# A change to a kernel

A Trainium2 kernel in raw Bass. Each change is traced through the code before it is run; then its result is given, and at the end why.

## The inputs

From the reference program:

~~~python
kernel_name = 'mk_decoder_preln_d1_seqx_r8_20c5a9'
~~~

The reference program's inputs, by name, type and shape:

~~~text
x: float32 [8, 128, 128]
ctx_1024: float32 [8, 128, 128]
L0_attn_Wq: float32 [128, 128]
L0_attn_Wk: float32 [128, 128]
L0_attn_Wv: float32 [128, 128]
L0_attn_Wo: float32 [128, 128]
L0_attn_log_c: float32 []
L0_attn_log_beta: float32 []
L0_xattn_igate_kernel: float32 [384, 4]
L0_xattn_igate_bias: float32 [4]
L0_xattn_fgate_kernel: float32 [384, 4]
L0_xattn_fgate_bias: float32 [4]
L0_xattn_outnorm_scale: float32 [128]
L0_ffn_router_w: float32 [8, 128]
L0_ffn_gate_w: float32 [8, 128, 256]
L0_ffn_gate_b: float32 [8, 256]
L0_ffn_up_w: float32 [8, 128, 256]
L0_ffn_up_b: float32 [8, 256]
L0_ffn_down_w: float32 [8, 256, 128]
L0_ffn_down_b: float32 [8, 128]
~~~

## The kernel

This version passes the check below. Parts that the changes do not touch are left out, as marked.

~~~python
import numpy as np
import concourse.bass as bass
from concourse import mybir
from contextlib import ExitStack
B, S, D = 8, 128, 128
NT = B * S
H, DH = 16, 8
XH, XD = 4, 32
E, F, FC = 8, 256, 2
CB = 4
NCH = B // CB
CT = CB * S
PB = 2
NP = B // PB
PT_ = PB * S
AFTER = {13: [("front", 0)], 14: [("front", 1)], 15: [("front", 2)], 16: [("front", 3)], 17: [("front", 4)],
         18: [("rows", 0)], 19: [("rows", 1)]}
HALF = S // 2
NU = 2 * B
UW = 768
SLOTS = 8
LN_EPS, ATT_EPS, HEAD_EPS = 1e-5, 1e-8, 1e-6
FAR = 1e30
C_ID = 0
C_BLK = 128
C_CM = 256
C_NSEL = 320
C_COL = C_NSEL + XH
(K_ONE, K_C, K_G1, K_G2, K_M3, K_M36, K_EPS, K_SEPS, K_R8, K_HALF, K_1, K_HEPS, K_EPSB) = range(13)
C_IOTA = C_COL + 16
C_TOT = C_IOTA + CB * E
B_ID = 0
B_SEL = 128
B_SEL2 = B_SEL + 8
B_MASK = B_SEL2 + 2 * S
B_SLOT = B_MASK + S
B_TOT = B_SLOT + 4
LN_SHIFT = float(np.exp(2 * (0.693 - 0.25)))
def constants():
# ... lines 40 to 61 left out
    c[:, C_IOTA:] = np.tile(np.arange(E), CB)[None, :]
# ... lines 63 to 74 left out
def head_rows():
    p = np.arange(128)
    return (8 * (p // 32 % 2) + 2 * (p % 4) + p // 64) * DH + p // 4 % DH
def stack_rows():
    r = np.zeros((128, 4, PT_), np.float32)
    row = np.arange(128)
    r[(row // DH % SLOTS == 6) & (row % DH >= 3) & (row % DH < 6)] = 1.0
    return r.astype(mybir.dt.np(mybir.dt.bfloat16))
def decoder_layer(nc, x, ctx, ctx_t, wq_t, wk_t, wv_t, wo_t, log_c, log_beta, ig_k, ig_b, fg_k, fg_b,
# ... lines 84 to 87 left out
    ALU, ACT, AX = mybir.AluOpType, mybir.ActivationFunctionType, mybir.AxisListType
    es = ExitStack()
    with es:
        def sb(name, shape, dt=fp32):
            return es.enter_context(nc.sbuf_tensor(name, shape, dt))
        def over(old, shape, dt=fp32, at=0):
            n = int(np.prod(shape[1:]))
            axes = " ".join("abcd"[:len(shape) - 1])
            flat = old[0:shape[0], at:at + n]
            flat = flat if dt == fp32 else flat.bitcast(dt)
            return flat.rearrange(f"p ({axes}) -> p {axes}", **dict(zip("abcd", shape[1:])))
        def sem(name):
            return es.enter_context(nc.semaphore(name))
        q_dram = nc.dram_tensor("q_split", [NP, 4, SLOTS, DH, 4, PT_], bf16, kind="Internal").ap()
        k_dram = nc.dram_tensor("k_split", [NP, SLOTS, 2, 2, DH, 4, PT_], bf16, kind="Internal").ap()
        n_dram = nc.dram_tensor("n_split", [NP, 2, 2, DH, 4, PT_], bf16, kind="Internal").ap()
# ... lines 104 to 130 left out
        mv = sb("mv", [128, 2, CB, 2])
        rs = sb("rs", [128, 2, 5, CB])
# ... lines 133 to 190 left out
        hst = over(dist_mem, [128, 8, CB * XH], at=6 * NT + 640)
# ... lines 192 to 205 left out
        P1 = es.enter_context(nc.psum_tensor("P1", [128, 2, 512], fp32))
        P2 = es.enter_context(nc.psum_tensor("P2", [128, 2, 512], fp32))
        P3 = es.enter_context(nc.psum_tensor("P3", [128, 2, 512], fp32))
        PO = es.enter_context(nc.psum_tensor("PO", [128, 512], fp32))
        PM = es.enter_context(nc.psum_tensor("PM", [128, 512], fp32))
# ... lines 211 to 222 left out
        sm = {n: sem(n) for n in names}
# ... lines 224 to 228 left out
            def __init__(self, i, k):
                self.i, self.k = i, k
            def __add__(self, d):
                return At(self.i, self.k + d)
            def __sub__(self, d):
                return At(self.i, self.k - d)
            def there(self):
                return self.i is not None or 0 <= self.k < NU
            def n(self, more=0):
                v = self.k + more
                if self.i is None:
                    return v if v > 0 else None
                assert v > 0, "a wait on a register stays above zero"
                return self.i * 4 + v
            def batch(self, more=0):
                v = 2 * (self.k // 4) + (self.k % 2) + more
                if self.i is None:
                    return v
                assert v > 0, "a wait on a register stays above zero"
                return self.i * 2 + v
            def ends_batch(self):
                return self.k % 4 >= 2 and self.there()
        def wait(eng, name, n):
            if n is None or (isinstance(n, int) and n <= 0):
                return
            eng.wait_ge(sm[name], n)
        def pass_waits(eng):
            eng.sem_inc(sm["passed"], 1)
        def steps(eng, step, first, last, lo, hi, after):
            for s in range(first, lo):
                step(At(None, s))
            with eng.Fori(0, (hi - lo + 1) // 4) as i:
                for j in range(4):
                    step(At(i, lo + j))
            for s in range(hi + 1, NU + 5):
                if s <= last:
                    step(At(None, s))
                after(s)
        def linker(eng, name):
            count = [0]
            def link(ins):
                count[0] += 1
                ins.then_inc(sm[name], 1)
                eng.wait_ge(sm[name], count[0])
            return link
        NO = {(k, c): 2 * k + c for k in range(3) for c in range(NCH)}
        def chunk(t, c):
            return t[:, c * CB:(c + 1) * CB, :]
        def tok(t, c, b=None):
            return t[:, c * CT:(c + 1) * CT] if b is None else t[:, c * CT + b * S:c * CT + (b + 1) * S]
        def wide(t, *shape):
            return t.broadcast_to(list(shape))
        def load_stack(sp, bp, k):
            n = bass.ds(bp, 1)
            for j in range(2):
                r = slice(j * HALF, (j + 1) * HALF)
                q = q_dram[n, 2 * j + k].rearrange("a s d g (m t) -> (a s d) (g m) t", t=HALF)
                sp.dma_start(sq_[k][r, :, j, :], q).then_inc(stack_in[k], 16)
                sp.dma_start(sk_[k][r, :, :], k_dram[n, :, j, k].rearrange("a s d g t -> (a s) d (g t)")).then_inc(stack_in[k], 16)
                last = slice(j * HALF + HALF - DH, (j + 1) * HALF)
                sp.dma_start(sn_[k][last, :, :], n_dram[n, j, k].rearrange("a d g t -> (a d) (g t)")).then_inc(stack_in[k], 16)
        def load_values(sp, bp, k):
            sp.dma_start(v_st[k][:, :, :], vab[:, bass.ds(bp * PB, PB), k, :]).then_inc(sm[f"v{k}_in"], 16)
        def front_banks(c):
            return (P1[:, 0, :], P1[:, 1, :]) if c == 0 else (P3[:, 0, :], P3[:, 1, :])
        def exp_bank(m):
            return (P1 if m < CB else P3)[:, m % 2, :]
        def cross_bank(m):
            return (PO, PM)[m % 2][:, :] if m < CB else P1[:, m % 2, :]
        def back_banks(c):
            return (PM[:, :], PO[:, :]) if c == 0 else (P3[:, 0, :], P3[:, 1, :])
        @block.sync
        def _(sp):
# ... lines 302 to 324 left out
            sp.wait_ge(sm["stack0"], 32)
            for c in range(NCH):
                sp.wait_ge(sm["split_done"], c + 1)
                sp.wait_ge(sm["low_done"], 2 * c + 2)
# ... lines 329 to 354 left out
            def next_stack(bp, k):
                sp.wait_ge(sm["d2_full"], bp * 4 + (2 * k - 2))
                sp.wait_ge(sm["n1_full"], bp * 4 + (2 * k - 2))
                load_stack(sp, bp, k)
            def next_values(bp, k):
                sp.wait_ge(sm["pv_done"], bp * 4 + (2 * k - 2))
                load_values(sp, bp, k)
            for k in range(2):
                next_stack(1, k)
            with sp.Fori(2, NP) as bp:
                for k in range(2):
                    next_stack(bp, k)
                    next_values(bp - 1, k)
            for k in range(2):
                next_values(NP - 1, k)
            for c in range(NCH):
                sp.wait_ge(sm["y_done"], E * (c + 1))
                sp.dma_start(out.rearrange("b s d -> s b d")[:, c * CB:(c + 1) * CB, :],
                             chunk(acc, c)).then_inc(sm["out_done"], 16)
            sp.wait_ge(sm["out_done"], 16 * NCH)
        @block.gpsimd
        def _(pool):
            link = linker(pool, "chain_p")
            pool.memset(eps_col[:, :], LN_EPS)
            pool.memset(wg_raw[:, :, :], 0.0).then_inc(sm["init_done"], 1)
            link(pool.memset(vab[:, :, :, :], 0.0))
# ... lines 381 to 388 left out
            pool.wait_ge(sm["cb_in"], 16)
            for c in range(NCH):
                pool.tensor_copy(split[c][:, 0, 7, :], cb[:, B_SLOT:B_SLOT + 1].to_broadcast([128, CT]))
                pool.tensor_copy(split[c][:, 1, 6, :], cb[:, B_SLOT + 1:B_SLOT + 2].to_broadcast([128, CT]))
            for c in range(NCH):
                for s in range(2):
                    pool.wait_ge(sm["split_c"], 2 * c + s + 1)
# ... lines 396 to 399 left out
            def step(s):
                g = s - 1
                if g.there():
                    wait(pool, "dist_done", g.n(1))
                    for i in range(2):
# ... lines 405 to 407 left out
                        cm = cf[:, C_CM:C_CM + HALF].unsqueeze(1).broadcast_to([128, 2, HALF])
                        pool.tensor_tensor(wideq, wideq, cm, ALU.add)
                        last = pool.tensor_tensor(near, near, cm, ALU.add)
                    last.then_inc(sm["causal_done"], 1)
                g = s + 1
                if g.there():
                    wait(pool, "e2_done", g.n(1))
                    wait(pool, "dist_done", g.n(-1))
                    pass_waits(pool)
                    pool.tensor_scalar(m_gt[:, g.k % 2, :], e2[:, g.k % 2, :], 4.0 - ATT_EPS, None,
                                       ALU.is_gt).then_inc(sm["gt_done"], 1)
            def zeros(s):
                if s == 5:
                    for n in range(NP):
                        pool.wait_ge(stored[n], 96)
                    pool.memset(arow[:, :], 0.0)
                    pool.memset(w1_mem[:, :], 0.0)
                    pool.memset(xblk[0][:, :, :, :], 0.0).then_inc(sm["xblk0"], 1)
            for s in range(-1, 7):
                step(At(None, s))
                zeros(s)
            with pool.Fori(0, 2) as i:
                for j in range(4):
                    step(At(i, 7 + j))
            for s in range(15, NU + 1):
                step(At(None, s))
            pool.memset(xblk[1][:, :, :, :], 0.0).then_inc(sm["xblk0"], 1)
            pool.wait_ge(sm["ctx_in"], 32)
            pool.tensor_copy(ctx1[:, :, :, 0:XD], ctx_sb[:, :, :].rearrange("p b (h d) -> p b h d", h=XH)).then_inc(sm["par_a"], 1)
            pool.wait_ge(sm["exp_in"], 48)
            def prepare(z, e, slot):
                w = wgu[:, bass.ds(e, 1), :, :].rearrange("p a g f -> p (a g f)")
                hi = whi[:, slot].rearrange("p g f -> p (g f)")
                lo = wlo[:, slot].rearrange("p g f -> p (g f)")
                if not isinstance(z, int) or z >= 2:
                    pool.wait_ge(sm["gu_full"], z * 2 - 2)
                pool.tensor_copy(hi, w).then_inc(sm["whi_done"], 1)
                pool.wait_ge(sm["whi_done"], z + 1)
                pass_waits(pool)
                pool.tensor_tensor(lo, w, hi, ALU.subtract).then_inc(sm["w_ready"], 1)
            prepare(0, 0, 0)
            prepare(1, 1, 1)
            with pool.Fori(1, E // 2) as i:
                for j in range(2):
                    prepare(i * 2 + j, i * 2 + j, j)
            with pool.Fori(0, E // 2) as i:
                for j in range(2):
                    prepare(i * 2 + (E + j), i * 2 + j, j)
        @block.scalar
        def _(act):
            link = linker(act, "chain_a")
            A = act.activation
            act.preload_act_table_set("natural_log_exp_and_others")
            def parameters():
                act.wait_ge(sm["cf_in"], 16)
                act.wait_ge(sm["par_in"], 32)
                link(A(par_w[:, 0, :], par[:, :], ACT.Abs))
                link(A(par_w[:, 1, :], par_w[:, 0, :], ACT.Exp, scale=-1.0))
                A(par_w[:, 2, :], par_w[:, 1, :], ACT.Ln, bias=col(K_1)).then_inc(sm["par_ln"], 1)
            def rstd_start(n, var, eps, done, before, store):
                act.wait_ge(sm[before], n)
                link(A(store[0], var, ACT.Ln, bias=eps))
                A(store[1], store[0], ACT.Exp, scale=-0.5).then_inc(sm[done], 1)
            def norm_rstd(n):
                wait(act, "xn_done", CB * (n - 1))
                rstd_start(CB * (n + 1), mv[:, n % 2, :, 1], eps_col[:, :], "r0_done", "mv_done",
                           (rs[:, n % 2, 0, :], rs[:, n % 2, 1, :]))
            def evacuate_xT(n, src, dst):
                act.wait_ge(sm["tr_full"], n + 1)
                A(dst, src, ACT.Copy).then_inc(sm["xT_done"], 1)
            act.wait_ge(sm["init_done"], 1)
            norm_rstd(NO[0, 0])
            parameters()
            evacuate_xT(NO[0, 0], PM[:, :], tok(xT, 0))
            norm_rstd(NO[0, 1])
            for c in range(NCH):
                wait(act, "split_b", 2 * c)
                wait(act, "nrm_full", 2 * c)
                for s in range(2):
                    act.wait_ge(sm["qk_full"], 2 * c + s + 1)
                    sign = 1.0 if s == 0 else -2.0
                    A(split[c][:, s, 0:3, :] if s == 0 else split[c][:, s, 1:6:2, :],
                      P1[:, s, :].unsqueeze(1).broadcast_to([128, 3, CT]), ACT.Copy, scale=sign)
                    A(qkf[:, s, :], P1[:, s, :], ACT.Copy, scale=sign).then_inc(sm["qkf_done"], 1)
                    A(qk_sq[:, s, :], P1[:, s, :], ACT.Square).then_inc(sm["sq_done"], 1)
                if c == 0:
                    evacuate_xT(NO[0, 1], PM[:, :], tok(xT, 1))
                act.wait_ge(sm["v_full"], c + 1)
                act.wait_ge(sm["init_done"], 2)
# ... lines 497 to 510 left out
                for s in range(2):
                    act.wait_ge(sm["nrm_full"], 2 * c + s + 1)
                    bias = {} if s == 0 else {"bias": col(K_C)}
                    A(u0[:, s, :], P2[:, s, :], ACT.Identity, scale=coef[:, :], **bias)
                    A(wn[:, s, :], P2[:, s, :], ACT.Identity, scale=coef[:, :], **bias).then_inc(sm["wn_done"], 1)
            def step(s):
                u, t = s + 1, s - 3
                p = u.k % 2
                ps1, ps2 = (P[:, :, 0:384] for P in (P1, P2))
                def row(t, w=None):
                    r = t[:, :] if w is None else t[:, w, :]
                    return r.rearrange("p (i n) -> p i n", i=2)
                if u.there():
# ... lines 524 to 560 left out
            def front(c, k):
                n = NO[1, c]
                if k == 0:
                    norm_rstd(n)
                if k == 2:
                    act.wait_ge(sm["tr_full"], n + 1)
                    A(tok(xT, c), front_banks(c)[0], ACT.Copy).then_inc(sm["xT_done"], 1)
                if k == (2 if c == 0 else 5):
                    act.wait_ge(sm["xblk0"], c + 1)
                    for h in range(XH):
# ... lines 571 to 586 left out
            def rows(m):
                act.wait_ge(sm["ex_full"], m + 1)
                wait(act, "cT_done", m - 1)
                for h in range(XH):
                    last = A(dT[:, m % 2, h, :], exp_bank(m)[:, h * S:(h + 1) * S], ACT.Exp,
                             bias=aT[:, m // CB, m % CB, h:h + 1])
                last.then_inc(sm["dT_done"], 1)
            def back(c, k):
                n = NO[2, c]
                if k == 0:
                    act.wait_ge(sm["hc_done"], c + 1)
                    A(hq[:, :, :], hc[:, :, :], ACT.Square).then_inc(sm["hq_done"], 1)
                if k == 1:
                    rstd_start(c + 1, hst[:, 2, :], col(K_HEPS), "hr_done", "hvar_done", (hst[:, 3, :], hst[:, 4, :]))
                if k == 2:
                    norm_rstd(n)
                if k == 4:
                    evacuate_xT(n, back_banks(c)[0], tok(x3T, c))
                    act.wait_ge(sm["xT_done"], n + 1)
                    A(tok(xhi, c), tok(x3T, c), ACT.Copy).then_inc(sm["xhi_done"], 1)
                if k == 5:
                    act.wait_ge(sm["re_done"], c + 1)
                    A(rt[:, 2, :, :], rt[:, 1, :, :], ACT.Exp).then_inc(sm["rexp_done"], 1)
                if k == 6:
                    act.wait_ge(sm["wT_full"], c + 1)
                    wait(act, "bias_full", c)
                    A(wtsT[:, :], back_banks(c)[0][0:E, :], ACT.Copy).then_inc(sm["wT_done"], 1)
            def silu(z, e):
                for f in range(FC):
                    n = z * 2 + (f + 1)
                    act.wait_ge(sm["gu_full"], n)
                    wait(act, "h_done", n - 2)
                    P = (P1, P2)[f]
                    pass_waits(act)
                    A(sil[:, f, :], P[:, 0, :], ACT.Silu,
                      bias=gub[:, 0, bass.ds(e * FC + f, 1)]).then_inc(sm["sil_done"], 1)
            def after(s):
                for stage, k in AFTER.get(s, ()):
                    front(0, k) if stage == "front" else rows(k)
            steps(act, step, -1, NU + 4, 5, 12, after)
            front(1, 0)
            rows(2)
            front(1, 2)
            rows(3)
            front(1, 3)
            front(1, 5)
            back(0, 0)
            back(0, 1)
            front(1, 4)
            rows(4)
            back(0, 2)
            rows(5)
            rows(6)
            back(0, 4)
            rows(7)
            back(0, 5)
            for z in range(E):
                silu(z, z)
                for k in {0: (6,), 1: (0,), 2: (1,), 3: (2,), 5: (4,), 6: (5,), 7: (6,)}.get(z, ()):
                    back(0 if z == 0 else 1, k)
            with act.Fori(0, E) as e:
                silu(e + E, e)
        @block.vector
        def _(dve):
            link = linker(dve, "chain_d")
            V = dve
            V.memset(sq_[0][:, :, :, :], 0.0)
            V.memset(sq_[1][:, :, :, :], 0.0).then_inc(sm["zeroed"], 1)
            def parameters():
                dve.wait_ge(sm["par_in"], 32)
                dve.wait_ge(sm["cf_in"], 16)
                link(V.tensor_scalar(par_w[:, 3, :], par[:, :], 0.0, None, ALU.max))
                dve.wait_ge(sm["par_ln"], 1)
                link(V.tensor_tensor(par_w[:, 3, :], par_w[:, 3, :], par_w[:, 2, :], ALU.add))
                V.tensor_scalar(nbeta[:, :], par_w[:, 3, 1:2], 0.5, -0.25, ALU.add, ALU.mult)
                V.scalar_tensor_tensor(coef[:, :], par_w[:, 3, 0:1], col(K_C), col(K_ONE), ALU.mult,
                                       ALU.add).then_inc(sm["coef_done"], 1)
            def refine(var, eps, r0, t, r):
                link(V.tensor_tensor(t, r0, r0, ALU.mult))
                link(V.scalar_tensor_tensor(t, var, eps, t, ALU.add, ALU.mult))
                link(V.tensor_scalar(t, t, -0.5, 1.5, ALU.mult, ALU.add))
                link(V.tensor_tensor(r, r0, t, ALU.mult))
            def norm_stats(n, src, c):
                p = n % 2
                for b in range(CB):
                    last = V.bn_stats(bst[:, p, b, :], src[:, c * CB + b, :])
                link(last)
                for b in range(CB):
                    V.bn_aggr(mv[:, p, b, :], bst[:, p, b, :]).then_inc(sm["mv_done"], 1)
            def norm_rows(n, src, c):
                p = n % 2
                dve.wait_ge(sm["r0_done"], n + 1)
                refine(mv[:, p, :, 1], LN_EPS, rs[:, p, 1, :], rs[:, p, 2, :], rs[:, p, 4, :])
                wait(dve, "tr_full", n)
                for b in range(CB):
                    V.tensor_scalar(xn[:, b, :], src[:, c * CB + b, :], mv[:, p, b, 0:1], rs[:, p, 4, b:b + 1],
                                    ALU.subtract, ALU.mult).then_inc(sm["xn_done"], 1)
            for c in range(NCH):
                dve.wait_ge(x_in[c], 16)
                norm_stats(NO[0, c], x_sb, c)
                norm_rows(NO[0, c], x_sb, c)
                if c == 0:
                    parameters()
            for c in range(NCH):
                for s in range(2):
                    sp_ = split[c][:, s]
                    first = sp_[:, s, :]
                    mid = sp_[:, 3:5, :] if s == 0 else sp_[:, 2:5:2, :]
                    dve.wait_ge(sm["qkf_done"], 2 * c + s + 1)
                    wait(dve, "low_done", 2 * c)
                    V.tensor_tensor(r1[:, s, :], qkf[:, s, :], first, ALU.subtract).then_inc(sm["split_b"], 1)
                    dve.wait_ge(sm["split_b"], 2 * c + s + 1)
                    V.tensor_copy(mid, r1[:, s, :].unsqueeze(1).broadcast_to([128, 2, CT])).then_inc(sm["split_c"], 1)
                for s in range(2):
                    dve.wait_ge(sm["wn_done"], 2 * c + s + 1)
                    link(V.scalar_tensor_tensor(w1[:, s, :], u0[:, s, :], col(K_G1), wn[:, s, :], ALU.mult, ALU.add))
                    link(V.tensor_copy(u1[:, s, :], w1[:, s, :]))
                    dst = split[c][:, 0, 6, :] if s == 0 else ksl[:, :]
                    link(V.scalar_tensor_tensor(dst, u1[:, s, :], col(K_G2), w1[:, s, :], ALU.mult, ALU.add))
                V.tensor_scalar(split[c][:, 1, 7, :], ksl[:, :], col(K_M3), None, ALU.mult)
                V.tensor_scalar(nsl[:, c, :], ksl[:, :], col(K_M36), None, ALU.mult).then_inc(sm["split_done"], 1)
            def step(s):
                def row(t, w):
                    return t[:, w, :].rearrange("p (i n) -> p i n", i=2)
# ... lines 711 to 720 left out
                if s.there():
# ... lines 722 to 724 left out
                    wait(dve, "dist_done", s.n(-1))
                    V.scalar_tensor_tensor(row(da, p), row(l1, p), 2.0, n1, ALU.mult, ALU.add).then_inc(sm["da_done"], 1)
                    wait(dve, "ge_done", s.n(1))
                    wait(dve, "wt_done", s.n(1))
# ... lines 729 to 733 left out
                if s.there():
                    wait(dve, "sel_done", s.n(1))
                    wait(dve, "lp_done", s.n(-1))
                    V.scalar_tensor_tensor(prod[:, p, :], e2[:, p, :], ATT_EPS, wt[:, p, :], ALU.add,
                                           ALU.mult).then_inc(sm["prod_done"], 1)
                if low.there():
                    wait(dve, "causal_done", low.n(1))
# ... lines 741 to 746 left out
                if t.ends_batch():
                    dve.wait_ge(sm["o_rec_done"], t.batch(1))
                    V.tensor_tensor(o_n[:, bl, :, :], o_sb[:, :, 0:DH],
                                    o_rec[:, :].unsqueeze(2).broadcast_to([128, H, DH]), ALU.mult).then_inc(sm["o_done"], 1)
                if low.there():
                    wait(dve, "nm0_done", low.n(1))
# ... lines 753 to 755 left out
                if t.ends_batch():
                    dve.wait_ge(sm["wo_full"], t.batch(1))
                    b = bass.ds(t.batch(1) - 1, 1)
                    V.tensor_tensor(x1[:, b, :].rearrange("p a d -> p (a d)"), PM[:, 0:128],
                                    x_sb[:, b, :].rearrange("p a d -> p (a d)"), ALU.add).then_inc(sm["x1_done"], 1)
                if near.there():
                    wait(dve, "e2_done", near.n(1))
                    wait(dve, "sel_done", near.n(-1))
                    V.tensor_scalar(m_ge[:, near.k % 2, :], e2[:, near.k % 2, :], ATT_EPS, 0.01, ALU.add,
                                    ALU.is_ge).then_inc(sm["ge_done"], 1)
                if low.there():
# ... lines 767 to 779 left out
            def front(c, k):
                n = NO[1, c]
                if k == 0:
                    if c == 0:
                        dve.wait_ge(sm["misc_in"], 160)
                        link(V.tensor_copy(wg[:, 0, :], wg_raw[:, 0, :]))
                        V.tensor_tensor(wg[:, 1, :], wg_raw[:, 1, :], wg_raw[:, 2, :], ALU.add).then_inc(sm["wg_done"], 1)
                    dve.wait_ge(sm["x1_done"], CB * (c + 1))
                    norm_stats(n, x1, c)
                if k == 1:
                    norm_rows(n, x1, c)
                if k == 3:
                    fr = slice(32, 36)
                    dve.wait_ge(sm["abs_done"], c + 1)
                    link(V.tensor_scalar(frow[fr, 1, :], front_banks(c)[1][fr, :], gb[fr, :], 0.0, ALU.add, ALU.min))
                    dve.wait_ge(sm["l1p_done"], c + 1)
                    link(V.tensor_tensor(lf[:, :], frow[fr, 1, :], frow[fr, 0, :], ALU.subtract))
                    for b in range(CB):
                        cols = slice(b * S, (b + 1) * S)
                        last = V.tensor_tensor_scan(cs[:, cols], col(K_1, slice(0, 4)).to_broadcast([4, S]), lf[:, cols], 0.0, ALU.mult, ALU.add)
                    link(last)
                if k == (3 if c == 0 else 5):
                    wait(dve, "rT_full", c)
                    dve.wait_ge(sm["xblk0"], 1)
                    link(V.scalar_tensor_tensor(arow[0:4, :], front_banks(c)[1][0:4, :], gb[0:4, :], cs[:, :], ALU.add, ALU.subtract))
                    for b in range(CB):
                        cols = slice(b * S, (b + 1) * S)
                        last = V.tensor_tensor_scan(runmax[c][:, cols], arow[0:4, cols], arow[0:4, cols], -3e38, ALU.max, ALU.max)
                    link(last)
                    V.tensor_tensor(arow[32:36, :], cs[:, :], runmax[c][:, :], ALU.add).then_inc(sm["a_done"], 1)
            def rows(m):
                dve.wait_ge(sm["qk2_full"], m + 1)
                dve.wait_ge(sm["dT_done"], m + 1)
                wait(dve, "hh_full", m - 1)
                V.scalar_tensor_tensor(cT[:, m % 2].rearrange("p h s -> p (h s)"), P2[:, m % 2, :], XD ** -0.5,
                                       dT[:, m % 2].rearrange("p h s -> p (h s)"), ALU.mult,
                                       ALU.mult).then_inc(sm["cT_done"], 1)
            def outs(m):
                dve.wait_ge(sm["hh_full"], m + 1)
                V.tensor_copy(hs[:, m % CB, :, :],
                              cross_bank(m)[:, 0:132].rearrange("p (h n) -> p h n", h=XH)).then_inc(sm["hs_done"], 1)
            def back(c, k):
                n = NO[2, c]
                full = [128, CB * XH, XD]
                if k == 0:
                    dve.wait_ge(sm["hs_done"], CB * (c + 1))
                    dve.wait_ge(sm["enm_done"], c + 1)
                    hall = hs[:, :, :, :].rearrange("p b h n -> p (b h) n")
                    enm_ = enm[:, c, :, :].rearrange("p b h -> p (b h)")
                    link(V.scalar_tensor_tensor(hden[:, 0, :], hall[:, :, XD], -1.0, enm_, ALU.mult, ALU.max))
                    link(V.tensor_tensor(hden[:, 0, :], hden[:, 0, :], hall[:, :, XD], ALU.max))
                    link(V.tensor_scalar(hden[:, 1, :], hden[:, 0, :], 1e-6, None, ALU.add))
                    link(V.reciprocal(hden[:, 2, :], hden[:, 1, :]))
                    link(V.tensor_tensor(hn[:, :, :], hall[:, :, 0:XD], hden[:, 2, :].unsqueeze(2).broadcast_to(full), ALU.mult))
                    link(V.tensor_reduce(hst[:, 0, :], hn[:, :, :], AX.X, ALU.add))
                    link(V.tensor_scalar(hst[:, 1, :], hst[:, 0, :], 1.0 / XD, None, ALU.mult))
                    V.tensor_tensor(hc[:, :, :], hn[:, :, :], hst[:, 1, :].unsqueeze(2).broadcast_to(full), ALU.subtract).then_inc(sm["hc_done"], 1)
                if k == 1:
                    dve.wait_ge(sm["hq_done"], c + 1)
                    link(V.tensor_reduce(hst[:, 5, :], hq[:, :, :], AX.X, ALU.add))
                    V.tensor_scalar(hst[:, 2, :], hst[:, 5, :], 1.0 / XD, None, ALU.mult).then_inc(sm["hvar_done"], 1)
                if k == 2:
                    dve.wait_ge(sm["hr_done"], c + 1)
                    refine(hst[:, 2, :], HEAD_EPS, hst[:, 4, :], hst[:, 6, :], hst[:, 7, :])
                    link(V.tensor_tensor(hn[:, :, :], hc[:, :, :], hst[:, 7, :].unsqueeze(2).broadcast_to(full), ALU.mult))
                    hb = hn[:, :, :].rearrange("p (b h) n -> p b (h n)", b=CB)
                    link(V.tensor_tensor(hb, hb, scale_row[:, :].unsqueeze(1).broadcast_to([128, CB, D]), ALU.mult))
                    link(V.tensor_tensor(chunk(x2, c), chunk(x1, c), hb, ALU.add))
                    norm_stats(n, x2, c)
                if k == 3:
                    norm_rows(n, x2, c)
                if k == 4:
                    dve.wait_ge(sm["xhi_done"], c + 1)
                    V.tensor_tensor(tok(xlo, c), tok(x3T, c), tok(xhi, c), ALU.subtract).then_inc(sm["xhl_done"], 1)
                if k == 5:
                    dve.wait_ge(sm["lg_full"], c + 1)
                    V.tensor_copy(lg[:, :, :], back_banks(c)[1][:, 0:CB * E].rearrange("p (b e) -> p b e", b=CB)).then_inc(sm["lg_done"], 1)
                    dve.wait_ge(sm["lg_done"], c + 1)
                    for b in range(CB):
                        last = V.max(top[:, b, :], lg[:, b, :])
                    link(last)
                    for b in range(CB):
                        V.max_index(topi[:, b, :], top[:, b, :], lg[:, b, :])
                    all_ = [128, CB, E]
                    link(V.tensor_tensor(rt[:, 1, :, :], lg[:, :, :], top[:, :, 0:1].broadcast_to(all_), ALU.subtract))
                    V.tensor_copy(rt[:, 0, :, 0:2], topi[:, :, 0:2]).then_inc(sm["re_done"], 1)
                    dve.wait_ge(sm["re_done"], c + 1)
                    iota = cf[:, C_IOTA:C_IOTA + CB * E].rearrange("p (b e) -> p b e", b=CB)
                    V.tensor_tensor(rt[:, 3, :, :], iota, rt[:, 0, :, 0:1].broadcast_to(all_), ALU.is_equal)
                    link(V.tensor_tensor(rt[:, 4, :, :], iota, rt[:, 0, :, 1:2].broadcast_to(all_), ALU.is_equal))
                    link(V.tensor_tensor(rt[:, 3, :, :], rt[:, 3, :, :], rt[:, 4, :, :], ALU.add))
                    dve.wait_ge(sm["rexp_done"], c + 1)
                    link(V.tensor_tensor(rt[:, 4, :, :], rt[:, 2, :, :], rt[:, 3, :, :], ALU.mult))
                    V.tensor_reduce(rsum[:, 0, :], rt[:, 2, :, :], AX.X, ALU.add)
                    link(V.tensor_reduce(rsum[:, 1, :], rt[:, 4, :, :], AX.X, ALU.add))
                    link(V.scalar_tensor_tensor(rsum[:, 2, :], rsum[:, 0, :], 1e-9, rsum[:, 1, :], ALU.mult, ALU.add))
                    link(V.reciprocal(rsum[:, 3, :], rsum[:, 2, :]))
                    V.tensor_tensor(chunk(wts, c), rt[:, 4, :, :], rsum[:, 3, :].unsqueeze(2).broadcast_to(all_), ALU.mult).then_inc(sm["wts_done"], 1)
                if k == 7:
                    dve.wait_ge(sm["bias_full"], c + 1)
                    V.tensor_tensor(chunk(acc, c), chunk(x2, c), back_banks(c)[1].rearrange("p (b d) -> p b d", b=CB),
                                    ALU.add).then_inc(sm["acc_done"], 1)
            def hidden(z, e, slot):
                for f in range(FC):
                    dve.wait_ge(sm["sil_done"], z * 2 + (f + 1))
                    if not isinstance(z, int) or z >= 2:
                        dve.wait_ge(sm["y_full"], z - 1)
                    V.scalar_tensor_tensor(hT[:, 2 * slot + f, :], (P1, P2)[f][:, 1, :],
                                           gub[:, 1, bass.ds(e * FC + f, 1)], sil[:, f, :], ALU.add,
                                           ALU.mult).then_inc(sm["h_done"], 1)
            def weigh(z, e, c, slot):
                dve.wait_ge(sm["y_full"], z + 1)
                if not isinstance(z, int) or z >= 1:
                    dve.wait_ge(sm["y_done"], z)
                P = (PO, PM)[slot]
                for b in range(CB):
                    t = c * CB + b
                    last = V.scalar_tensor_tensor(acc[:, t, :], P[:, b * D:(b + 1) * D], wts[:, t, bass.ds(e, 1)],
                                                  acc[:, t, :], ALU.mult, ALU.add)
                last.then_inc(sm["y_done"], 1)
            def after(s):
                for stage, k in AFTER.get(s, ()):
                    front(0, k) if stage == "front" else rows(k)
            steps(dve, step, -1, NU + 4, 5, 12, after)
            front(1, 0)
            outs(0)
            rows(2)
            front(1, 1)
            outs(1)
            rows(3)
            outs(2)
            outs(3)
            back(0, 0)
            front(1, 3)
            back(0, 1)
            front(1, 5)
            rows(4)
            back(0, 2)
            rows(5)
            outs(4)
            back(0, 3)
            rows(6)
            outs(5)
            rows(7)
            outs(6)
            back(0, 4)
            outs(7)
            back(0, 5)
            for z in range(E + 1):
                hidden(z, z % E, z % 2)
                if z == 0:
                    back(0, 7)
                else:
                    weigh(z - 1, z - 1, 0, (z - 1) % 2)
                for k in {0: (0,), 1: (1,), 2: (2,), 3: (3,), 5: (4,), 6: (5,), 8: (7,)}.get(z, ()):
                    back(1, k)
            dve.wait_ge(sm["acc_done"], NCH)
            with dve.Fori(0, E // 2 - 1) as i:
                for j in range(2):
                    hidden(i * 2 + (E + 1 + j), i * 2 + (1 + j), (1 + j) % 2)
                    weigh(i * 2 + (E + j), i * 2 + j, 1, j)
            hidden(2 * E - 1, E - 1, 1)
            weigh(2 * E - 2, E - 2, 1, 0)
            weigh(2 * E - 1, E - 1, 1, 1)
        @block.tensor
        def _(pe):
            def mm(out_, lhsT, rhs, start=True, stop=True, **more):
                return nc.tensor.matmul(out_, lhsT, rhs, start=start, stop=stop, **more)
            def transpose_rows(n, P):
                pe.wait_ge(sm["xn_done"], CB * (n + 1))
                for b in range(CB):
                    last = mm(P[:, b * S:(b + 1) * S], xn[:, b, :], ident, is_transpose=True)
                last.then_inc(sm["tr_full"], 1)
            pe.wait_ge(sm["cf_in"], 16)
            pe.wait_ge(sm["wqkv_in"], 48)
            others = wv_sb[:, :].rearrange("p (m q n) -> p m q n", m=4, q=2)[:, :, 1, :]
            for c in range(NCH):
                if c == 0:
                    transpose_rows(NO[0, 0], PM)
                pe.wait_ge(sm["xT_done"], NO[0, c] + 1)
                for s, w in enumerate((wq_sb, wk_sb)):
                    wait(pe, "sq_done", 2 * c)
                    mm(P1[:, s, :], w[:, :], tok(xT, c)).then_inc(sm["qk_full"], 1)
                if c == 0:
                    transpose_rows(NO[0, 1], PM)
                wait(pe, "v_done", c)
                for b in range(CB):
                    mm(P3[:, 0, b * S:(b + 1) * S], tok(xT, c, b), wv_sb[:, :])
                for b in range(CB):
                    last = mm(P3[HALF:128, 1, b * 64:(b + 1) * 64], tok(xT, c, b)[:, 0:HALF], others)
# ... lines 970 to 974 left out
            def scores(u, P, right, done):
                k, bl = u.k % 4 // 2, u.k % 2
                keys = bl * S
                for g in range(4):
                    i, j = g // 2, g % 2
                    q = [sq_[k][:, (g * PB + bl) * 2 + m].rearrange("p h t -> p (h t)") for m in range(2)]
                    mm(P[:, i, j * S:(j + 1) * S], q[1], right[k][:, g, keys:keys + S])
                    last = mm(P[:, i, 2 * S + j * HALF:2 * S + (j + 1) * HALF], q[0], right[k][:, g, keys:keys + HALF])
                last.then_inc(sm[done], 1)
            def pair_count(u, each):
                m = (u.k // 4 + 1) * each
                return m if u.i is None else u.i * each + m
            def step(s):
                u = s + 1
# ... lines 989 to 1007 left out
                if t.there():
# ... lines 1009 to 1014 left out
                    elif v == 3:
                        o = t.batch()
                    else:
                        o = None
                    if o is not None:
                        wait(pe, "o_copied", o)
                    out_ = PO[:, bl * 144:(bl + 1) * 144]
                    for i in range(2):
# ... lines 1023 to 1028 left out
                        for h in range(2):
                            w = pT[:, t.k % 2, i * 384 + 2 * S + h * HALF:i * 384 + 2 * S + (h + 1) * HALF]
                            first = 2 * (4 * k + 2 * i) + h
                            dst = out_[0:HALF, first * 9:first * 9 + 36].rearrange("p (q n) -> p q n", n=18)[:, :, 0:9] \
                                if first * 9 + 36 <= 144 else None
                            if dst is None:
                                dst = out_[0:HALF, (first - 1) * 9:(first - 1) * 9 + 36].rearrange(
                                    "p (q n) -> p q n", n=18)[:, :, 9:18]
# ... lines 1037 to 1049 left out
                if t.there():
                    wait(pe, "shift_done", t.n(1))
                    wait(pe, "pT_done", t.n())
                    for i in range(2):
                        for q in range(3):
# ... lines 1055 to 1058 left out
                            pick = cb[:, at:at + 1].to_broadcast([128, S]) if q < 2 \
                                else cb[:, B_SEL2 + i * S:B_SEL2 + (i + 1) * S]
                            last = mm(P3[:, i, cols], pick, shift[:, :], start=False)
                    last.then_inc(sm["t_full"], 1)
# ... lines 1063 to 1075 left out
            def front(c, k):
                if k == 1:
                    pe.wait_ge(sm["e2_done"] if c == 0 else sm["pT_done"], NU)
                    transpose_rows(NO[1, c], front_banks(c)[0])
                if k == 2:
                    pe.wait_ge(sm["ctx_in"], 32)
                    pe.wait_ge(sm["wg_done"], 1)
                    pe.wait_ge(sm["xT_done"], NO[1, c] + 1)
                    G = front_banks(c)[1]
                    mm(G[0:36, :], wg[:, 0, :], tok(xT, c), stop=False)
# ... lines 1086 to 1092 left out
            def rows(m):
                c, b = m // CB, m % CB
                if b == 0:
                    pe.wait_ge(sm["aT_done"], c + 1)
                    pe.wait_ge(sm["sel_done"], NU)
                if m % CB >= 2:
                    pe.wait_ge(sm["dT_done"], m - 1)
                for h in range(XH):
                    mm(exp_bank(m)[:, h * S:(h + 1) * S], ident_b, cb[:, B_MASK:B_MASK + S], stop=False)
                    pick = cf[:, C_NSEL + h:C_NSEL + h + 1].to_broadcast([128, S])
                    last = mm(exp_bank(m)[:, h * S:(h + 1) * S], pick, runmax_all[c][:, b * S:(b + 1) * S],
                              start=False)
                last.then_inc(sm["ex_full"], 1)
                wait(pe, "cT_done", m - 1)
                mm(P2[:, m % 2, :], tok(ctxT, c, b), xblk[c][:, b].rearrange("p h s -> p (h s)")).then_inc(sm["qk2_full"], 1)
            def outs(m):
                if m == 0:
                    pe.wait_ge(sm["par_a"], 1)
                    pe.wait_ge(sm["o_copied"], B)
                    pe.wait_ge(sm["x1_done"], B)
                if m == CB:
                    pe.wait_ge(sm["dT_done"], CB)
                pe.wait_ge(sm["cT_done"], m + 1)
                if m % CB >= 2:
                    pe.wait_ge(sm["hs_done"], m - 1)
                for h in range(XH):
                    last = mm(cross_bank(m)[:, h * 33:(h + 1) * 33], cT[:, m % 2, h, :], ctx1[:, m, h, :])
                last.then_inc(sm["hh_full"], 1)
            def back(c, k):
                T, U = back_banks(c)
                if k == 3:
                    pe.wait_ge(sm["hs_done"] if c == 0 else sm["dT_done"], CB if c == 0 else B)
                    transpose_rows(NO[2, c], T)
                if k == 4:
                    pe.wait_ge(sm["xT_done"], NO[2, c] + 1)
                    for b in range(CB):
                        last = mm(U[:, b * E:(b + 1) * E], tok(x3T, c, b), rw[:, :])
                    last.then_inc(sm["lg_full"], 1)
                if k == 6:
                    pe.wait_ge(sm["wts_done"], c + 1)
                    for b in range(CB):
                        last = mm(T[0:E, b * S:(b + 1) * S], wts[:, c * CB + b, :], ident, is_transpose=True)
                    last.then_inc(sm["wT_full"], 1)
                if k == 7:
                    pe.wait_ge(sm["lg_done"], c + 1)
                    pe.wait_ge(sm["wT_done"], c + 1)
                    for b in range(CB):
                        last = mm(U[:, b * D:(b + 1) * D], wtsT[:, b * S:(b + 1) * S], db[:, :])
                    last.then_inc(sm["bias_full"], 1)
            def gate_up(z, c, slot):
                pe.wait_ge(sm["w_ready"], z + 1)
                if isinstance(z, int) and z == 0:
                    pe.wait_ge(sm["exp_in"], 48)
                    pe.wait_ge(sm["hs_done"], B)
                if isinstance(z, int) and z == c * E:
                    pe.wait_ge(sm["xhl_done"], c + 1)
                for f in range(FC):
                    wait(pe, "h_done", z * 2 + (f - 1))
                    P = (P1, P2)[f]
                    for g in range(2):
                        cols = slice(f * 128, (f + 1) * 128)
                        mm(P[:, g, :], whi[:, slot, g, cols], tok(xhi, c), stop=False)
                        mm(P[:, g, :], whi[:, slot, g, cols], tok(xlo, c), start=False, stop=False)
                        last = mm(P[:, g, :], wlo[:, slot, g, cols], tok(xhi, c), start=False)
                    last.then_inc(sm["gu_full"], 1)
            def down(z, e, slot):
                pe.wait_ge(sm["h_done"], z * 2 + 2)
                if isinstance(z, int) and z == 0:
                    pe.wait_ge(sm["acc_done"], 1)
                if not isinstance(z, int) or z >= 2:
                    pe.wait_ge(sm["y_done"], z - 1)
                P = (PO, PM)[slot]
                for b in range(CB):
                    for f in range(FC):
                        last = mm(P[:, b * D:(b + 1) * D], hT[:, 2 * slot + f, b * S:(b + 1) * S],
                                  wd[:, bass.ds(e * FC + f, 1), :].rearrange("p a d -> p (a d)"),
                                  start=(f == 0), stop=(f == FC - 1))
                last.then_inc(sm["y_full"], 1)
            def after(s):
                for stage, k in AFTER.get(s, ()):
                    front(0, k) if stage == "front" else rows(k)
            steps(pe, step, -2, NU + 4, 5, 12, after)
            outs(0)
            rows(2)
            outs(1)
            rows(3)
            front(1, 1)
            outs(2)
            front(1, 2)
            outs(3)
            front(1, 4)
            rows(4)
            rows(5)
            outs(4)
            rows(6)
            outs(5)
            back(0, 3)
            rows(7)
            outs(6)
            back(0, 4)
            outs(7)
            for z in range(E + 1):
                gate_up(z, z // E, z % 2)
                if z == 0:
                    back(0, 6)
                    back(0, 7)
                else:
                    down(z - 1, z - 1, (z - 1) % 2)
                for k in {4: (3,), 5: (4,), 7: (6,), 8: (7,)}.get(z, ()):
                    back(1, k)
            with pe.Fori(0, E // 2 - 1) as i:
                for j in range(2):
                    gate_up(i * 2 + (E + 1 + j), 1, (1 + j) % 2)
                    down(i * 2 + (E + j), i * 2 + j, j)
            gate_up(2 * E - 1, 1, 1)
            down(2 * E - 2, E - 2, 0)
            down(2 * E - 1, E - 1, 1)
def kernel(**inputs):
    import concourse.bacc as bacc
    from concourse.bass_utils import run_bass_kernel_spmd as run
    a = {n: np.asarray(v) for n, v in inputs.items()}
    att = lambda n: np.ascontiguousarray(a["L0_attn_" + n].T)
    const_f, const_b = constants()
    by_unit = lambda t: np.ascontiguousarray(t.reshape(E, FC, 128).transpose(2, 0, 1).reshape(128, E * FC))
    arrays = {
        "x": a["x"], "ctx": a["ctx_1024"],
        "ctx_t": np.ascontiguousarray(a["ctx_1024"].transpose(2, 0, 1).reshape(D, NT)),
        "wq_t": np.ascontiguousarray(att("Wq")[:, head_rows()]), "wk_t": np.ascontiguousarray(att("Wk")[:, head_rows()]),
        "wv_t": att("Wv"), "wo_t": att("Wo"),
        "log_c": a["L0_attn_log_c"].reshape(1, 1), "log_beta": a["L0_attn_log_beta"].reshape(1, 1),
        "ig_k": a["L0_xattn_igate_kernel"], "ig_b": a["L0_xattn_igate_bias"].reshape(XH, 1),
        "fg_k": a["L0_xattn_fgate_kernel"], "fg_b": a["L0_xattn_fgate_bias"].reshape(XH, 1),
        "norm_scale": a["L0_xattn_outnorm_scale"].reshape(1, D),
        "router_t": np.ascontiguousarray(a["L0_ffn_router_w"].T),
        "gate_w": a["L0_ffn_gate_w"], "gate_b": by_unit(a["L0_ffn_gate_b"]),
        "up_w": a["L0_ffn_up_w"], "up_b": by_unit(a["L0_ffn_up_b"]),
        "down_w": a["L0_ffn_down_w"], "down_b": a["L0_ffn_down_b"],
        "const_f": const_f, "const_b": const_b, "stack_init": stack_rows(),
    }
    nc = bacc.Bacc("TRN2", target_bir_lowering=False, num_devices=1)
    args = [nc.dram_tensor(n, v.shape, mybir.dt.from_np(v.dtype), kind="ExternalInput").ap() for n, v in arrays.items()]
    out = nc.dram_tensor("out", (B, S, D), mybir.dt.float32, kind="ExternalOutput").ap()
    decoder_layer(nc, *args, out)
    r = run(nc, [arrays], core_ids=[0])
    return r.results[0]["out"]
~~~

## The check

Each version is built for the chip and then run in the instruction-level simulator with its race detector on. The run must end, and the outputs must be finite and agree with the reference within bounds. A version can fail by a data race, a semaphore race, a deadlock, NaN or inf, wrong values, a read of memory that it has not written, or a refusal by the build. The simulator fills memory that was never written with NaN and refuses most reads of bytes that still belong to an earlier tile. The race detector takes semaphore waits and drains, with what follows from them, as order. Queue order serves between TensorE's matmuls and transposes, except in the row-tile case below; on another engine it does not order a compute instruction's write after an earlier compute instruction's read, whatever the distance. It also counts as data races, when nothing orders them, two engines on one PSUM bank and 32-partition quadrant, reads included; two matmuls from different row tiles of one tiling mode into one bank and quadrant; and two Pool instructions in which different Q7 cores both read or both write the same 16 partitions, the cores being counted from each operand's start partition. A wait on an engine's compute instruction covers its earlier compute instructions. Most reads of SBUF or PSUM bytes last written under another tensor's name are refused, padding included.

## Change 1, to the kernel above

~~~diff
--- before.py
+++ after.py
@@ -640,11 +640,11 @@
             back(0, 4)
             rows(7)
             back(0, 5)
-            for z in range(E):
-                silu(z, z)
-                for k in {0: (6,), 1: (0,), 2: (1,), 3: (2,), 5: (4,), 6: (5,), 7: (6,)}.get(z, ()):
+            for z in range(E + 2):
+                silu(z, z % E)
+                for k in {0: (6,), 1: (0,), 5: (4,), 6: (5,), 7: (6,)}.get(z, ()):
                     back(0 if z == 0 else 1, k)
-            with act.Fori(0, E) as e:
+            with act.Fori(2, E) as e:
                 silu(e + E, e)
         @block.vector
         def _(dve):
@@ -666,6 +666,13 @@
                 link(V.scalar_tensor_tensor(t, var, eps, t, ALU.add, ALU.mult))
                 link(V.tensor_scalar(t, t, -0.5, 1.5, ALU.mult, ALU.add))
                 link(V.tensor_tensor(r, r0, t, ALU.mult))
+            def inverse_root(var, eps, t, r):
+                i32 = mybir.dt.int32
+                link(V.tensor_scalar(t, var, eps, None, ALU.add))
+                link(V.tensor_scalar(r.bitcast(i32), t.bitcast(i32), 1, None, ALU.logical_shift_right))
+                link(V.tensor_scalar(r.bitcast(i32), r.bitcast(i32), -1, 0x5F3759DF, ALU.mult, ALU.add))
+                for _ in range(3):
+                    refine(var, eps, r, t, r)
             def norm_stats(n, src, c):
                 p = n % 2
                 for b in range(CB):
@@ -675,8 +682,12 @@
                     V.bn_aggr(mv[:, p, b, :], bst[:, p, b, :]).then_inc(sm["mv_done"], 1)
             def norm_rows(n, src, c):
                 p = n % 2
-                dve.wait_ge(sm["r0_done"], n + 1)
-                refine(mv[:, p, :, 1], LN_EPS, rs[:, p, 1, :], rs[:, p, 2, :], rs[:, p, 4, :])
+                if n == NO[2, 1]:
+                    dve.wait_ge(sm["mv_done"], CB * (n + 1))
+                    inverse_root(mv[:, p, :, 1], LN_EPS, rs[:, p, 2, :], rs[:, p, 4, :])
+                else:
+                    dve.wait_ge(sm["r0_done"], n + 1)
+                    refine(mv[:, p, :, 1], LN_EPS, rs[:, p, 1, :], rs[:, p, 2, :], rs[:, p, 4, :])
                 wait(dve, "tr_full", n)
                 for b in range(CB):
                     V.tensor_scalar(xn[:, b, :], src[:, c * CB + b, :], mv[:, p, b, 0:1], rs[:, p, 4, b:b + 1],
@@ -839,8 +850,12 @@
                     link(V.tensor_reduce(hst[:, 5, :], hq[:, :, :], AX.X, ALU.add))
                     V.tensor_scalar(hst[:, 2, :], hst[:, 5, :], 1.0 / XD, None, ALU.mult).then_inc(sm["hvar_done"], 1)
                 if k == 2:
-                    dve.wait_ge(sm["hr_done"], c + 1)
-                    refine(hst[:, 2, :], HEAD_EPS, hst[:, 4, :], hst[:, 6, :], hst[:, 7, :])
+                    if c == 0:
+                        dve.wait_ge(sm["hr_done"], c + 1)
+                        refine(hst[:, 2, :], HEAD_EPS, hst[:, 4, :], hst[:, 6, :], hst[:, 7, :])
+                    else:
+                        dve.wait_ge(sm["hvar_done"], c + 1)
+                        inverse_root(hst[:, 2, :], HEAD_EPS, hst[:, 6, :], hst[:, 7, :])
                     link(V.tensor_tensor(hn[:, :, :], hc[:, :, :], hst[:, 7, :].unsqueeze(2).broadcast_to(full), ALU.mult))
                     hb = hn[:, :, :].rearrange("p (b h) n -> p b (h n)", b=CB)
                     link(V.tensor_tensor(hb, hb, scale_row[:, :].unsqueeze(1).broadcast_to([128, CB, D]), ALU.mult))
@@ -891,6 +906,8 @@
                 dve.wait_ge(sm["y_full"], z + 1)
                 if not isinstance(z, int) or z >= 1:
                     dve.wait_ge(sm["y_done"], z)
+                if isinstance(z, int) and z == c * E:
+                    dve.wait_ge(sm["acc_done"], c + 1)
                 P = (PO, PM)[slot]
                 for b in range(CB):
                     t = c * CB + b
@@ -925,21 +942,18 @@
             back(0, 4)
             outs(7)
             back(0, 5)
-            for z in range(E + 1):
+            for z in range(E + 2):
                 hidden(z, z % E, z % 2)
                 if z == 0:
                     back(0, 7)
                 else:
-                    weigh(z - 1, z - 1, 0, (z - 1) % 2)
+                    weigh(z - 1, (z - 1) % E, (z - 1) // E, (z - 1) % 2)
                 for k in {0: (0,), 1: (1,), 2: (2,), 3: (3,), 5: (4,), 6: (5,), 8: (7,)}.get(z, ()):
                     back(1, k)
-            dve.wait_ge(sm["acc_done"], NCH)
-            with dve.Fori(0, E // 2 - 1) as i:
+            with dve.Fori(0, (E - 2) // 2) as i:
                 for j in range(2):
-                    hidden(i * 2 + (E + 1 + j), i * 2 + (1 + j), (1 + j) % 2)
-                    weigh(i * 2 + (E + j), i * 2 + j, 1, j)
-            hidden(2 * E - 1, E - 1, 1)
-            weigh(2 * E - 2, E - 2, 1, 0)
+                    hidden(i * 2 + (E + 2 + j), i * 2 + (2 + j), j)
+                    weigh(i * 2 + (E + 1 + j), i * 2 + (1 + j), 1, (1 + j) % 2)
             weigh(2 * E - 1, E - 1, 1, 1)
         @block.tensor
         def _(pe):
@@ -1191,21 +1205,19 @@
             outs(6)
             back(0, 4)
             outs(7)
-            for z in range(E + 1):
+            for z in range(E + 2):
                 gate_up(z, z // E, z % 2)
                 if z == 0:
                     back(0, 6)
                     back(0, 7)
                 else:
-                    down(z - 1, z - 1, (z - 1) % 2)
+                    down(z - 1, (z - 1) % E, (z - 1) % 2)
                 for k in {4: (3,), 5: (4,), 7: (6,), 8: (7,)}.get(z, ()):
                     back(1, k)
-            with pe.Fori(0, E // 2 - 1) as i:
+            with pe.Fori(0, (E - 2) // 2) as i:
                 for j in range(2):
-                    gate_up(i * 2 + (E + 1 + j), 1, (1 + j) % 2)
-                    down(i * 2 + (E + j), i * 2 + j, j)
-            gate_up(2 * E - 1, 1, 1)
-            down(2 * E - 2, E - 2, 0)
+                    gate_up(i * 2 + (E + 2 + j), 1, j)
+                    down(i * 2 + (E + 1 + j), i * 2 + (1 + j), (1 + j) % 2)
             down(2 * E - 1, E - 1, 1)
 def kernel(**inputs):
     import concourse.bacc as bacc
~~~

### Trace

1. Hunks in order.
 - ACT tail: `range(E)` becomes `range(E + 2)`, `silu(z, z % E)`. Entries `2: (1,)` and `3: (2,)` go, so `back(1, 1)` and `back(1, 2)` are no longer issued. The register loop becomes `Fori(2, E)`. Touches `sil`, P1, P2, `hr_done`, `r0_done`.
 - New `inverse_root` on DVE, with int32 bitcasts of `t` and `r`.
 - `norm_rows`: n = 5 waits `mv_done` and uses `inverse_root` on `rs[:, 1, 2]` and `rs[:, 1, 4]`.
 - `back(1, 2)` on DVE: waits `hvar_done`, uses `hst` rows 6 and 7.
 - `weigh`: wait on `acc_done` when z is an int equal to c*E.
 - DVE and PE tails: ten unrolled experts, three trips of two, then one closing `weigh` or `down`.

2. Removed ACT work. `back(1, 1)` gave the second `hr_done`, and `back(1, 2)` called `norm_rstd(5)`, which gave the sixth `r0_done`. Does any wait still need them? `hr_done` is waited only in DVE `back`, now under `if c == 0`, value 1. `r0_done` is waited in `norm_rows` with n + 1, and n = 5 takes the other branch; n = 4 needs 5, supplied by the calls for n = 0..4. In the printed code no wait is orphaned.

3. Lost order through ACT. `norm_rstd(5)` had `wait(act, "xn_done", 16)`, which stood between the reads of `rs[:, 1, 4, b]` in `norm_rows(3)` and their rewrite at n = 5. What orders that rewrite now? `dve.wait_ge(sm["mv_done"], 24)` waits for all `bn_aggr` of n = 5, issued on DVE after `norm_rows(3)`, and a wait on an engine's compute instruction covers its earlier compute instructions. So the old reads are finished before `rs[:, 1, 2]` and `rs[:, 1, 4]` are written.
 The rewrite of `mv[:, 1]` by n = 5 also follows ACT's Ln read at n = 3, because DVE waited `r0_done` ≥ 4 in `norm_rows(3)`.
 `xn` is still held by `wait(dve, "tr_full", 5)`.

4. Values of `mv_done`: CB per norm, six norms, 24 in total, all from DVE. CB * (5 + 1) = 24 is met only by the last increment. `hvar_done`: one per c, and DVE waits for 2. Is the second increment ordered after ACT's wait for 1? DVE passes `hr_done` ≥ 1 in `back(0, 2)` before `back(1, 1)`, and that increment follows ACT's wait. The overwrite of `hst[:, 2]` that ACT read at c = 0 is ordered by the same wait.

5. `inverse_root` instruction by instruction.
 - `t = var + eps`, fp32, linked. `var` is `mv[:, 1, :, 1]` (step 2, four elements) or `hst[:, 2, :]`, each awaited.
 - `r = t >> 1` as int32. The Trainium skill, on scalar operands and raw-bit mode, says logical shifts are exact on the 32-bit lane with a raw immediate. Input and output are both int32, so nothing is converted.
 - `r = r * -1 + 0x5F3759DF` on int32. Does the arithmetic survive? The Trainium skill's VectorE page says integer operands are converted to fp32 and are exact only below 2^24. For a variance near 1 the bits are 0x3F800000, shifted 0x1FC00000, about 5.3e8; the sum is near 1.06e9, where fp32 spacing is 64. An error of some 64 to 128 units in a mantissa of 2^23 is about 1e-5 relative. The result lies between 0 and 1.6e9, inside int32, so it neither saturates nor turns negative.
 - The bit seed itself is off by up to about 3.4 percent, far above that rounding. Newton maps an error e to 1.5 e²: about 1.7e-3, then 4.5e-6, then below fp32 resolution. Three refinements suffice, however the final rounding to int32 is done.

6. `refine(var, eps, r, t, r)` with r0 the same as r: `t = r*r`, `t = (var+eps)*t`, `t = 1.5 - 0.5 t`, `r = r*t`. Each is linked, and the last reads and writes the same elements one for one. The first use in `norm_rows` or `back` follows a link. All operands are SBUF from partition 0, so no quadrants differ. `rs` has five rows and `hst` eight, so rows 4 and 7 are within bounds. The bitcast keeps the four-byte size and the tensor's name, and both bitcast views are fully written before they are read.

7. `hst` rows 6 and 7 at c = 1: their c = 0 readers were linked DVE instructions, so reuse is ordered. `hn` and `hc` have the same writers as before.

8. ACT trips. z = 0: `silu(0, 0)`, `back(0, 6)`. z = 1: `silu(1)`, `back(1, 0)`, giving `hq_done` 2 for DVE's `back(1, 1)` at z = 1; DVE's `hidden(1)` needs only `sil_done` 3 and 4, already issued. z = 2, 3, 4: silu alone. z = 5: `back(1, 4)` waits `tr_full` 6, from PE's `back(1, 3)` at z = 4, which needs `xn_done` 24 from DVE's z = 3. z = 8, 9: e = 0, 1. The loop has e = 2..7, hence z = 10..15. That makes 16 silu calls, 32 increments, with none repeated.

9. Can the shorter wait list let ACT overwrite something early? `silu` writes `sil[:, f]` after `h_done` ≥ n - 2, which holds back the previous reader. `back(1, 4)` waits `tr_full`, and `back(1, 5)` waits `re_done` 2, which covers all earlier DVE work. Neither relied on the removed waits.

10. PE trips. z = 0..9: `gate_up(z, z // E, z % 2)`, so z = 8 and 9 use c = 1; z = 8 equals c*E and waits `xhl_done` 2, from DVE's `back(1, 4)` at z = 5. `down` at z = 8 is `down(7, 7, 1)`, at z = 9 `down(8, 0, 0)`. First loop trip: `gate_up(10, 1, 0)`, `down(9, 1, 1)`, `gate_up(11, 1, 1)`, `down(10, 2, 0)`. Middle trip i = 1: `gate_up` 12, 13 and `down` 11, 12. Last, i = 2: `gate_up` 14, 15 and `down` 13, 14. Then `down(15, 7, 1)`. Slots equal z mod 2 throughout.

11. DVE trips. z = 9: `hidden(9, 1, 1)`, `weigh(8, 0, 1, 0)`. Loop i = 0: `hidden(10, 2, 0)`, `weigh(9, 1, 1, 1)`, `hidden(11, 3, 1)`, `weigh(10, 2, 1, 0)`. Last i = 2: `hidden` 14, 15 with e = 6, 7; `weigh` 13, 14 with e = 5, 6. Then `weigh(15, 7, 1, 1)`. Bank choice matches `down`. `hidden(z)` waits `y_full` z - 1, i.e. `down(z - 2)`, the last reader of that `hT` slot: right at z = 9 (8) and z = 10 (9).

12. The removed `dve.wait_ge(sm["acc_done"], NCH)`. Is `acc` chunk 1 ordered before `weigh(8)`? z = 8 with c = 1 satisfies `z == c * E`, so it waits `acc_done` 2, raised by DVE's `back(1, 7)` at z = 8, earlier in the queue. That needs `bias_full` 2, from PE at z = 8 after `down(7)`, which needs `h_done` 16 from `hidden(7)`; and `wT_done` 2, from ACT at z = 7. No cycle appears. For z = 0 the wait for 1 follows `back(0, 7)`. `wts` chunk 1 from z = 6 is covered by `y_done` ≥ 8.

13. The output DMA waits `y_done` 8, then 16: `weigh(7)` has c = 7 // 8 = 0, so eight calls per chunk hold.

14. The riskiest new access is the rewrite of `rs[:, 1, 4, :]` without the ACT detour, closed by `dve.wait_ge(sm["mv_done"], CB * (n + 1))`; next is the int32 seed, whose rounding three refinements absorb. What remains is builder treatment of the integer immediates, which the Trainium skill does not settle for this call form. The forecast is a pass.

Verdict before the run: it passes the check (chance of passing: 87 in 100).

### Result

The version passed the check.

## Why change 1 passed

A near version failed with a data race:

~~~text
RaceCondition: Single-core race (core 0)
READ(mv) without proper synchronization with prior op WRITE(mv) which is DVE instruction #446, but this READ is only synchronized with DVE instructions through #445.
Prior Instruction I-2077 : DVE BNStatsAggregate wait:S[chain_d]>=100 out=[dt.float32@mv_set+8:[[16, 128], [1, 2]]] in=[dt.float32@bst_set+24:[[48, 128], [1, 6]]]  update:S[mv_done]++1
[cut]
~~~

From that version to this one:

~~~diff
--- before.py
+++ after.py
@@ -684,4 +684,5 @@
                 p = n % 2
                 if n == NO[2, 1]:
+                    dve.wait_ge(sm["mv_done"], CB * (n + 1))
                     inverse_root(mv[:, p, :, 1], LN_EPS, rs[:, p, 2, :], rs[:, p, 4, :])
                 else:
~~~

`norm_stats` links only the last `bn_stats`; its four `bn_aggr` only increment `mv_done`. In the kernel before the change the DVE reached `refine` through `dve.wait_ge(sm["r0_done"], n + 1)`, and ACT raised `r0_done` after its own wait for `CB * (n + 1)` on `mv_done`, so the detour also covered the statistics. With `inverse_root` on the DVE itself, the first instruction reads `mv[:, p, :, 1]`, which the same engine wrote at the end of `back(1, 2)`; only `hidden(3)` and `weigh(2)` stand between, and none of their waits covers the `bn_aggr`. The line that keeps this right is `dve.wait_ge(sm["mv_done"], CB * (n + 1))`, value 24 for n = 5, the last of 24 increments.

The near version lacks exactly this line. Its message names the writer: BNStatsAggregate #446, `mv_set+8`, the start of the p = 1 half (b = 0), updating `mv_done`. The reader was synchronized only through #445, most likely the linked `bn_stats`: #446 itself waits for `chain_d` 100. The message does not print the reader; likely it is the first `tensor_scalar` of `inverse_root`.

The deciding rule is the message's: DVE queue order alone does not order this read after the write. The Trainium skill's VectorE page says that the pipeline drain does not make a same-engine read-after-write safe, but its trn2 measurement is of two consecutive instructions, and one intervening DVE op removed the stale read; with `hidden(3)` and `weigh(2)` between, it does not show that this read would be stale on a chip. The near version on a chip: not run.

The trace in hindsight. The forecast was right. Step 4 decided it, recounting `mv_done` to 24, with step 5's remark that `var` is "awaited".

Step 14 is false: "The riskiest new access is the rewrite of `rs[:, 1, 4, :]` without the ACT detour, closed by" the `mv_done` wait. The risky access is the read of `mv` after `bn_aggr`. The old `rs` reads in `norm_rows(3)` were already covered by later DVE `link` waits: the near version, without that wait, was still synchronized through #445.

The pass settles, for the build and simulator, step 14's doubt about "builder treatment of the integer immediates" and step 5's int32 seed. It settles neither for the chip.

To carry over. When a change moves work from another engine onto the DVE, list what the removed cross-engine wait also covered, and check that before each read of a result the DVE has just written there is still a wait from which that write's completion follows, such as one on that writer's semaphore at the full count or on a later DVE compute instruction, or an explicit drain.
